# A change to a kernel

A Trainium2 kernel in Tile for eight cores. Each change is traced through the code before it is run; then its result is given, and at the end why.

## The inputs

From the reference program:

~~~python
kernel_name = 'mk_adaln_d1_jaxref_r8_5e3a0b'
~~~

The reference program's inputs, by name, type and shape, before any split over the cores:

~~~text
L0_attn_x: bfloat16 [4, 1024, 128]
L0_attn_W_q: bfloat16 [128, 128]
L0_attn_W_k: bfloat16 [128, 128]
L0_attn_W_v: bfloat16 [128, 128]
L0_attn_W_o: bfloat16 [128, 128]
L0_ffn_sg: bfloat16 [352, 128]
L0_ffn_su: bfloat16 [352, 128]
L0_ffn_sd: bfloat16 [128, 352]
L0_ffn_rg: bfloat16 [7, 352, 128]
L0_ffn_ru: bfloat16 [7, 352, 128]
L0_ffn_rd: bfloat16 [7, 128, 352]
L0_ffn_wr: bfloat16 [7, 128]
L0_ffn_rb: bfloat16 [7]
L0_c: bfloat16 [4, 128]
L0_wmod: bfloat16 [128, 768]
~~~

## The kernel

This version passes the check below.

~~~python
import numpy as np
import ml_dtypes
import concourse.bass as bass
import concourse.tile as tile
from concourse import mybir
BF = mybir.dt.bfloat16
F32 = mybir.dt.float32
I32 = mybir.dt.int32
U32 = mybir.dt.uint32
ALU = mybir.AluOpType
ACT = mybir.ActivationFunctionType
AX = mybir.AxisListType
NT = 22
I_DIM = 352
EPS = 1e-5
def input_shard_spec():
    return {
        "L0_attn_x": (("core_a", "core_b"), None, None),
        "L0_c": (("core_a", "core_b"), None),
    }
def _tables():
    bf = ml_dtypes.bfloat16
    d = 8
    inv = 10000.0 ** (-2.0 * np.arange(4, dtype=np.float64) / d)
    pos = np.arange(1024, dtype=np.float64)
    ang = pos[None, :] * inv[:, None]
    cos = np.cos(ang)
    sin = np.sin(ang)
    ck = np.zeros((128, 1024))
    sk = np.zeros((128, 1024))
    for p in range(128):
        i = (p % 8) // 2
        ck[p] = cos[i]
        sk[p] = -sin[i] if p % 2 == 0 else sin[i]
    ktab = np.concatenate([ck[:, :512], sk[:, :512], ck[:, 512:], sk[:, 512:]], axis=1).astype(bf)
    sc = 1.0 / np.sqrt(8.0)
    qtab = np.zeros((2, 128, 128 + 512 * 2))
    k = np.arange(128)[:, None]
    i = np.arange(64)[None, :]
    for par in range(2):
        qtab[par, :, 0:64] = np.where(k <= 2 * i + par, 0.0, -30000.0)
        for g in range(2):
            sl = slice(512 * g + par, 512 * g + 512, 2)
            qtab[par, :, 128 + 512 * g : 384 + 512 * g] = ck[:, sl] * sc
            qtab[par, :, 384 + 512 * g : 640 + 512 * g] = sk[:, sl] * sc
    qtab = qtab.astype(bf)
    cst = np.zeros((128, 128 + 128 + 16 + 8))
    cst[:, 0:128] = np.eye(128)
    for p in range(128):
        cst[p ^ 1, 128 + p] = 1.0
        cst[p, 256 + p // 8] = 1.0
    cst[:, 272:280] = np.arange(8)[None, :]
    return ktab, qtab, cst.astype(bf)
def kernel(tc, ins, outs):
    nc = tc.nc
    out = outs[0]
    V, S, G, T = nc.vector, nc.scalar, nc.gpsimd, nc.tensor
    ktab_np, qtab_np, cst_np = _tables()
    ktab_d = nc.inline_tensor(ktab_np, name="ktab")
    qtab_d = nc.inline_tensor(qtab_np, name="qtab")
    cst_d = nc.inline_tensor(cst_np, name="cst")
    x_in = ins["L0_attn_x"]
    with (
        tc.sbuf_pool(name="const", bufs=1) as cp,
        tc.sbuf_pool(name="work", bufs=2) as wp,
        tc.sbuf_pool(name="pp", bufs=8) as pp,
        tc.psum_pool(name="acc", bufs=1) as ap,
        tc.psum_pool(name="aux", bufs=1) as xp,
    ):
        NOSYNC = mybir.DependencyInfo(mybir.DependencyClass.NoSync, mybir.DependencyReason.DATA)
        def after(a, b):
            tc.add_manual_dep(a.ins, b.ins.name, NOSYNC, reason="order")
        flip = [0, None]
        def aux(shape, dt=F32, name="aux"):
            flip[0] ^= 1
            if flip[1] is not None and flip[0]:
                return flip[1].tile(shape, dt, tag="ax", name=name)
            return xp.tile(shape, dt, tag="aux", name=name)
        zz = cp.tile([128, 288], BF, name="zz")
        V.memset(zz[:], 0.0)
        parp = T.snap(T.partition_id() % 2)
        hp_cm = tc.psum_pool(name="hp", bufs=6)
        hp = hp_cm.__enter__()
        def head(shape, dt=F32, name="head"):
            return hp.tile(shape, dt, tag="hp", name=name)
        wmt = head([128, 512], name="warm")
        def warm(n):
            for _ in range(n):
                T.matmul(wmt[:, 0:256], zz[:, 0:128], zz[:, 0:256], start=True, stop=True)
        warm(14)
        xt = cp.tile([128, 2, 2, 2, 128], BF, name="xt")
        xv = x_in[0, :, :].rearrange("(f k p j) d -> f k p j d", f=2, k=2, j=2)
        cst = cp.tile([128, 280], BF, name="cst")
        cT = cp.tile([128, 1], BF, name="cT")
        wmod = cp.tile([128, 768], BF, name="wmod")
        wnat = cp.tile([128, 4, 128], BF, name="wnat")
        ktab = cp.tile([128, 2, 2, 512], BF, name="ktab")
        qtab = cp.tile([128, 1152], BF, name="qtab")
        xq = cp.tile([128, 4, 128], BF, name="xq")
        gT = cp.tile([128, 1, NT * 128], BF, name="gT")
        uT = cp.tile([128, 1, NT * 128], BF, name="uT")
        dnat = cp.tile([128, NT * 128], BF, name="dnat")
        dsc = cp.tile([128, NT * 128], BF, name="dsc")
        dT = cp.tile([128, NT, 128], BF, name="dT")
        usp = cp.tile([128, 12, 128], BF, name="usp")
        wr = cp.tile([16, 128], BF, name="wr")
        rb = cp.tile([128, 8], BF, name="rb")
        epst = cp.tile([128, 1], F32, name="epst")
        V.memset(epst[:], EPS)
        V.memset(wr[:], 0.0)
        V.memset(rb[:], -1e30)
        sp = nc.sync
        S.dma_start(out=cT[:], in_=ins["L0_c"][:, :].rearrange("o d -> d o"))
        S.dma_start(out=wmod[:, 0:256], in_=ins["L0_wmod"][:, 0:256])
        S.preload_act_table_set("natural_log_exp_and_others")
        for k in range(2):
            sp.dma_start(out=xt[:, 0, k, :, :], in_=xv[0, k])
        wn = ["L0_attn_W_q", "L0_attn_W_k", "L0_attn_W_v", "L0_attn_W_o"]
        sp.dma_start(out=cst[:], in_=cst_d[:, :])
        sp.dma_start(out=wnat[:, 1, :], in_=ins[wn[1]][:, :])
        for i in (0, 2):
            sp.dma_start(out=wnat[:, i, :], in_=ins[wn[i]][:, :])
        pid = sp.partition_id()
        par = sp.snap(pid % 2)
        ktv = ktab_d[:, :].rearrange("p (f c t) -> p f c t", f=2, c=2)
        sp.dma_start(out=ktab[:, 0, :, :], in_=ktv[:, 0, :, :])
        sp.dma_start(out=qtab[:, 0:640], in_=qtab_d[bass.ds(par, 1), :, 0:640].squeeze(0))
        sp.dma_start(out=wmod[:, 256:768], in_=ins["L0_wmod"][:, 256:768])
        for k in range(2):
            sp.dma_start(out=xt[:, 1, k, :, :], in_=xv[1, k])
        sp.dma_start(out=ktab[:, 1, :, :], in_=ktv[:, 1, :, :])
        sp.dma_start(out=qtab[:, 640:1152], in_=qtab_d[bass.ds(par, 1), :, 640:1152].squeeze(0))
        sp.dma_start(out=wnat[:, 3, :], in_=ins[wn[3]][:, :])
        xqv = x_in[0, :, :].rearrange("(b p two) d -> two p b d", two=2, p=128)
        sp.dma_start(out=xq[:], in_=xqv[bass.ds(par, 1), :, :, :].squeeze(0))
        sp.dma_start(out=wr[0:7, :], in_=ins["L0_ffn_wr"][:, :])
        sp.dma_start(out=rb[:, 0:7], in_=ins["L0_ffn_rb"][:].unsqueeze(0).to_broadcast([128, 7]))
        sp.dma_start(out=dnat[:, 0:352], in_=ins["L0_ffn_sd"][:, :])
        sp.dma_start(
            out=dnat[:, 352:2816].rearrange("h (e i) -> h e i", e=7),
            in_=ins["L0_ffn_rd"][:, :, :].rearrange("e h i -> h e i"),
        )
        for t, s_, r_ in ((gT, "L0_ffn_sg", "L0_ffn_rg"), (uT, "L0_ffn_su", "L0_ffn_ru")):
            sp.dma_start_transpose(out=t[:, :, 0:352], in_=ins[s_][:, :])
            sp.dma_start_transpose(out=t[:, :, 352:2816], in_=ins[r_][:, :, :].rearrange("e i h -> (e i) h"))
        ident = cst[:, 0:128]
        perm = cst[:, 128:256]
        hmask = cst[:, 256:272]
        iota8 = cst[:, 272:280]
        hmf = cp.tile([128, 16], F32, name="hmf")
        G.tensor_copy(hmf[:], hmask)
        maskd = qtab[:, 0:64]
        sg = cp.tile([128, 3], F32, name="sg")
        sc = cp.tile([128, 2], BF, name="sc")
        S.activation(sg[:, 0:1], cT[:], ACT.Exp, scale=-1.0)
        S.activation(sg[:, 1:2], sg[:, 0:1], ACT.Ln, bias=1.0)
        S.activation(sg[:, 2:3], sg[:, 1:2], ACT.Exp, scale=-1.0)
        V.tensor_tensor(sg[:, 0:1], sg[:, 2:3], cT[:], ALU.mult)
        V.tensor_copy(sc[:, 0:1], sg[:, 0:1])
        V.tensor_tensor(sc[:, 1:2], sg[:, 0:1], sc[:, 0:1], ALU.subtract)
        mod = cp.tile([128, 6], F32, name="mod")
        modc = cp.tile([128, 4], F32, name="modc")
        def mod_part(i0, i1):
            pm = aux([128, 512], name="pm")
            for i in range(i0, i1):
                T.matmul(pm[:, 2 * i : 2 * i + 2], wmod[:, i * 128 : i * 128 + 128], sc[:], start=True, stop=True)
            V.tensor_reduce(mod[:, i0:i1], pm[:, 2 * i0 : 2 * i1].rearrange("p (i t) -> p i t", t=2), AX.X, ALU.add)
        mod_part(0, 2)
        V.tensor_scalar(modc[:, 0:1], mod[:, 1:2], 1.0, None, ALU.add)
        pw = ap.tile([128, 5, 128], BF, tag="acc", name="pw")
        wT = cp.tile([128, 5, 128], BF, name="wT")
        for i, (k, m) in enumerate(((1, ident), (1, perm), (0, ident), (0, perm), (2, ident))):
            T.transpose(pw[:, i, :], wnat[:, k, :], m)
        warm(4)
        S.activation(wT[:, 0:2, :], pw[:, 0:2, :], ACT.Copy)
        S.activation(wT[:, 2:5, :], pw[:, 2:5, :], ACT.Copy)
        hT = cp.tile([128, 1024], BF, name="hT")
        kT = cp.tile([128, 1024], BF, name="kT")
        vau = cp.tile([128, 8, 16, 9], BF, name="vau")
        qm = cp.tile([128, 2, 16, 256], BF, name="qm")
        pz4 = [cp.tile([128, 4, 256], BF, name=f"pz4_{i}") for i in range(3)]
        pz16 = [cp.tile([128, 16, 128], BF, name=f"pz16_{i}") for i in range(2)]
        G.memset(vau[:], 1.0)
        for t in pz4 + pz16:
            G.memset(t[:, :, 0:64], 0.0)
        def rsqrt(ve, nb):
            y = wp.tile([128, nb], F32, name="ry")
            t = wp.tile([128, nb], F32, name="rt")
            yi = wp.tile([128, nb], I32, name="ryi")
            V.tensor_scalar(yi[:], ve[:].bitcast(I32), 1, None, ALU.logical_shift_right)
            V.tensor_scalar(y[:].bitcast(I32), yi[:], -1.0, float(0x5F3759DF), ALU.mult, ALU.add)
            for cc in (-3.0, -12.0):
                if nb == 1:
                    V.scalar_tensor_tensor(t[:], y[:], ve[:], y[:], ALU.mult, ALU.mult)
                else:
                    V.tensor_tensor(t[:], y[:], y[:], ALU.mult)
                    V.tensor_tensor(t[:], t[:], ve[:], ALU.mult)
                V.scalar_tensor_tensor(y[:], t[:], cc, y[:], ALU.add, ALU.mult)
            return y
        NEWTON = 1.0 / 16.0
        def front(hf):
            st = wp.tile([128, 4, 6], F32, name="st")
            mv = wp.tile([128, 4, 2], F32, name="mv")
            rs = wp.tile([128, 4], F32, name="rs")
            rr = wp.tile([128, 4], F32, name="rr")
            mr = wp.tile([128, 1], F32, name="mr")
            xh = wp.tile([128, 4, 128], BF, name="xh")
            xf = xt[:, hf, :, :, :].rearrange("p k j d -> p (k j) d")
            for k in range(4):
                V.bn_stats(st[:, k, :], xf[:, k, :])
            for k in range(4):
                V.bn_aggr(mv[:, k, :], st[:, k, :])
            if hf == 0:
                S.activation(rr[:], mv[:, :, 1], ACT.Ln, bias=epst[:, 0:1])
                S.activation(rs[:], rr[:], ACT.Exp, scale=-0.5)
                pts = [head([128, 2, 128], BF, name="pt")[:] for _ in range(2)]
                V.scalar_tensor_tensor(mr[:], mv[:, 3, 0:1], -1.0, rs[:, 3:4], ALU.mult, ALU.mult)
                S.activation(xh[:, 3, :], xf[:, 3, :], ACT.Identity, scale=rs[:, 3:4], bias=mr[:])
            else:
                V.tensor_scalar_add(rr[:], mv[:, :, 1], EPS)
                rs = rsqrt(rr, 4)
                V.tensor_scalar_mul(rs[:], rs[:], NEWTON)
                ptb = aux([128, 4, 128], BF, name="pt")
                pts = [ptb[:, 0:2, :], ptb[:, 2:4, :]]
            for k in range(4):
                if hf or k < 3:
                    V.tensor_scalar(xh[:, k, :], xf[:, k, :], mv[:, k, 0:1], rs[:, k : k + 1], ALU.subtract, ALU.mult)
                T.transpose(pts[k // 2][:, k % 2, :], xh[:, k, :], ident)
            if hf == 0:
                warm(5)
            h0 = hf * 512
            for k in range(2):
                dst = hT[:, h0 + k * 256 : h0 + k * 256 + 256].rearrange("p (t j) -> p j t", j=2)
                if hf == 0 and k == 1:
                    S.activation(dst, pts[k], ACT.Identity, scale=modc[:, 0:1], bias=mod[:, 0:1])
                else:
                    V.tensor_scalar(dst, pts[k], modc[:, 0:1], mod[:, 0:1], ALU.mult, ALU.add)
            yield
            def pair(wi, rhs, tc_, ts_, dst, names, late=False):
                if hf == 0 and not late:
                    pa_ = head([128, 256], name="pk")[:]
                    pb_ = head([128, 256], name="pk")[:]
                else:
                    pb = aux([128, 2, 256], name="pk")
                    pa_, pb_ = pb[:, 0, :], pb[:, 1, :]
                T.matmul(pa_, wT[:, wi, :], rhs, start=True, stop=True)
                T.matmul(pb_, wT[:, wi + 1, :], rhs, start=True, stop=True)
                if hf == 0 and not late:
                    warm(5)
                t1 = wp.tile([128, 256], BF, name=names + "1")
                t2 = wp.tile([128, 256], BF, name=names + "2")
                a_ = V.tensor_tensor(t1[:], pa_, tc_, ALU.mult)
                if hf == 0 and not late:
                    S.activation(t2[:], pb_, ACT.Copy)
                    V.tensor_tensor(t2[:], t2[:], ts_, ALU.mult)
                else:
                    V.tensor_tensor(t2[:], pb_, ts_, ALU.mult)
                V.tensor_tensor(dst, t1[:], t2[:], ALU.add)
                return a_
            def kpart(k):
                c = h0 + k * 256
                tb = ktab[:, hf, :, k * 256 : k * 256 + 256]
                return pair(0, hT[:, c : c + 256], tb[:, 0, :], tb[:, 1, :], kT[:, c : c + 256], "k", late=(k == 1))
            q3 = wp.tile([128, 256], BF, name="q3")
            def qpart():
                o = 128 + 512 * hf
                return pair(2, hT[:, bass.ds(parp + h0, 256, step=2)], qtab[:, o : o + 256], qtab[:, o + 256 : o + 512], q3[:], "q")
            def mask(h, c=None):
                if c is not None:
                    return V.tensor_scalar(qm[:, hf, h, c : c + 128], q3[:, c : c + 128], hmask[:, h : h + 1], None, ALU.mult)
                if hf == 0 and h >= 13:
                    return G.tensor_scalar(qm[:, hf, h, :], q3[:], hmf[:, h : h + 1], None, ALU.mult)
                if hf == 0 and h == 3:
                    return S.activation(qm[:, hf, h, :], q3[:], ACT.Copy, scale=hmf[:, 3:4])
                return V.tensor_scalar(qm[:, hf, h, :], q3[:], hmask[:, h : h + 1], None, ALU.mult)
            def vpart():
                pv = aux([128, 4, 128], name="pv")
                for k in range(4):
                    T.matmul(pv[:, k, :], hT[:, h0 + k * 128 : h0 + k * 128 + 128], wT[:, 4, :], start=True, stop=True)
                dst = vau[:, hf * 4 : hf * 4 + 4, :, 0:8]
                src = pv[:].rearrange("p k (h d) -> p k h d", d=8)
                if hf == 0:
                    S.activation(dst, src, ACT.Copy)
                else:
                    V.tensor_copy(dst, src)
            if hf == 0:
                kpart(0)
                qpart()
                ms = [mask(h) for h in range(4)]
                vpart()
                for h in range(4, 16):
                    mask(h)
                after(kpart(1), ms[2])
            else:
                qpart()
                yield
                for h0_ in range(0, 16, 8):
                    for h in range(h0_, h0_ + 8):
                        dorder[0] = mask(h, 0)
                    yield
                kpart(0)
                yield
                vpart()
                yield
                for h in range(16):
                    mask(h, 128)
                yield
                kpart(1)
                yield
        dorder = [None]
        cnt = {"z4": 0, "z16": 0}
        last_exp = [None]
        last_sc = [None]
        def attention(Q0, W, kts, hooks={}):
            nblk = W // 128
            g, qo = Q0 // 256, Q0 % 256
            acc = ap.tile([128, 512], F32, tag="acc", name="acc")
            jobs = []
            for kt in kts:
                w = W - max(0, 64 * kt - Q0)
                nb = 512 // w
                nh = 2 * nb
                for h0 in range(0, 16, nh):
                    jobs.append((kt, h0, nb, w))
            def score(job):
                kt, h0, nb, w = job
                scp = big([128, 2, 512], name="scp")
                diag = 64 * kt >= Q0
                bias = []
                for a in range(2 if diag else 0):
                    bias.append(T.matmul(
                        scp[:, a, 0 : nb * w].rearrange("p (b c) -> p b c", b=nb)[:, :, 0:64],
                        ident,
                        maskd.unsqueeze(1).to_broadcast([128, nb, 64]),
                        start=True, stop=False, skip_group_check=True,
                    ))
                for i in range(2 * nb):
                    last_sc[0] = T.matmul(
                        scp[:, i // nb, (i % nb) * w : (i % nb) * w + w],
                        kT[:, kt * 128 : kt * 128 + 128],
                        qm[:, g, h0 + i, qo + W - w : qo + W],
                        start=not diag, stop=True, skip_group_check=diag,
                    )
                    if diag:
                        after(last_sc[0], bias[i // nb])
                return scp
            nxt = score(jobs[0])
            z0 = T.matmul(acc[:, 0 : nblk * 144], zz[:, 0:128], zz[:, 0 : nblk * 144], start=True, stop=True)
            after(z0, last_sc[0])
            for ji, (kt, h0, nb, w) in enumerate(jobs):
                scp = nxt
                nh = 2 * nb
                c0 = W - w
                odd = c0 % 128 == 64
                pad = 64 if odd else 0
                if odd:
                    if nh == 4:
                        P = pz4[cnt["z4"] % 3]
                        cnt["z4"] += 1
                    else:
                        P = pz16[cnt["z16"] % 2]
                        cnt["z16"] += 1
                else:
                    P = pp.tile([128, nh, w], BF, tag="P", name="P")
                last_exp[0] = S.activation(
                    P[:, :, pad : pad + w].rearrange("p (a b) c -> p a b c", a=2),
                    scp[:, :, 0 : nb * w].rearrange("p a (b c) -> p a b c", b=nb),
                    ACT.Exp,
                )
                if ji + 1 < len(jobs):
                    nxt = score(jobs[ji + 1])
                for h in hooks.get(ji, ()):
                    h()
                cb = c0 - pad
                for i in range(nh):
                    for b in range(nblk):
                        if 128 * b < cb:
                            continue
                        hd = h0 + i
                        a0 = b * 144 + hd * 9
                        mm = T.matmul(
                            acc[:, a0 : a0 + 9],
                            P[:, i, 128 * b - cb : 128 * b - cb + 128],
                            vau[:, kt, hd, :],
                            start=False, stop=False, skip_group_check=True,
                        )
                        after(mm, z0)
            return acc
        wrT = cp.tile([128, 8], F32, name="wrT")
        woT = cp.tile([128, 1, 128], BF, name="woT")
        identf = cp.tile([128, 128], F32, name="identf")
        def late_mod():
            mod_part(2, 6)
            G.tensor_scalar(modc[:, 1:2], mod[:, 4:5], 1.0, NEWTON, ALU.add, ALU.mult)
            gs = cp.tile([128, 2], F32, name="gs")
            gg = cp.tile([128, 2], F32, name="gg")
            gv = mod[:].rearrange("p (a b) -> p a b", b=3)[:, :, 2]
            G.tensor_scalar(gs[:], gv, 0.0, 2.0, ALU.is_ge, ALU.mult)
            G.tensor_scalar(gs[:], gs[:], -1.0, None, ALU.add)
            G.tensor_tensor(gg[:], gs[:], gv, ALU.mult)
            G.tensor_scalar(gg[:], gg[:], 0.25, None, ALU.max)
            G.tensor_tensor(modc[:, 2:4], gg[:], gs[:], ALU.mult)
            wos = cp.tile([128, 128], BF, name="wos")
            G.tensor_scalar(wos[:], wnat[:, 3, :], modc[:, 2:3], None, ALU.mult)
            sp.dma_start_transpose(out=woT[:], in_=wos[:])
            G.tensor_copy(identf[:], ident)
            wrb = cp.tile([128, 1, 16], BF, name="wrb")
            sp.dma_start_transpose(out=wrb[:], in_=wr[:])
            G.tensor_copy(wrT[:], wrb[:, 0, 0:8])
        def late_u():
            G.memset(usp[:], 0.0)
            for i, (t, o) in enumerate(((2, 96), (5, 64), (8, 32), (13, 96), (16, 64), (19, 32))):
                G.tensor_copy(usp[:, 2 * i, 0:o], uT[:, 0, t * 128 : t * 128 + o])
                G.tensor_copy(usp[:, 2 * i + 1, o:128], uT[:, 0, t * 128 + o : t * 128 + 128])
        def late_d():
            a_ = V.tensor_scalar(dsc[:], dnat[:], modc[:, 3:4], None, ALU.mult)
            after(a_, dorder[0])
            sp.dma_start_transpose(out=dT[:], in_=dsc[:])
        res = {}
        def chain(u0, acc, nb, late=False):
            bs = range(nb)
            av = acc[:, 0 : nb * 144].rearrange("p (b h e) -> p b h e", b=nb, e=9)
            rec = wp.tile([128, nb, 16], F32, name="rec")
            V.reciprocal(rec[:], av[:, :, :, 8])
            o = wp.tile([128, nb, 16, 8], BF, name="o")
            V.tensor_tensor(o[:], av[:, :, :, 0:8], rec[:].unsqueeze(3).to_broadcast([128, nb, 16, 8]), ALU.mult)
            yield
            po = aux([128, nb, 128], BF, name="po")
            for b in bs:
                T.transpose(po[:, b, :], o[:, b, :, :].rearrange("p h d -> p (h d)"), ident)
            oT = wp.tile([128, nb, 128], BF, name="oT")
            V.tensor_copy(oT[:], po[:])
            pa = aux([128, nb, 128], name="pa")
            for b in bs:
                T.matmul(pa[:, b, :], oT[:, b, :], woT[:, 0, :], start=True, stop=True)
            x1 = wp.tile([128, nb, 128], F32, name="x1", bufs=3)
            V.tensor_tensor(x1[:], pa[:], xq[:, u0 : u0 + nb, :], ALU.add)
            st = wp.tile([128, nb, 6], F32, name="st2")
            mv = wp.tile([128, nb, 2], F32, name="mv2")
            ve = wp.tile([128, nb], F32, name="ve2")
            for b in bs:
                V.bn_stats(st[:, b, :], x1[:, b, :])
            for b in bs:
                V.bn_aggr(mv[:, b, :], st[:, b, :])
            V.tensor_scalar_add(ve[:], mv[:, :, 1], EPS)
            y = rsqrt(ve, nb)
            xh = wp.tile([128, nb, 128], F32, name="xh2")
            p2 = aux([128, nb, 128], F32, name="p2")
            for b in bs:
                V.tensor_scalar(xh[:, b, :], x1[:, b, :], mv[:, b, 0:1], y[:, b : b + 1], ALU.subtract, ALU.mult)
                T.transpose(p2[:, b, :], xh[:, b, :], identf[:])
            h2 = wp.tile([128, nb, 128], BF, name="h2", bufs=3)
            h2f = wp.tile([128, nb, 128], F32, name="h2f")
            V.tensor_scalar(h2[:], p2[:], modc[:, 1:2], mod[:, 3:4], ALU.mult, ALU.add)
            if not late:
                V.tensor_scalar(h2f[:], p2[:], modc[:, 1:2], mod[:, 3:4], ALU.mult, ALU.add)
            else:
                S.activation(h2f[:], p2[:], ACT.Identity, scale=modc[:, 1:2], bias=mod[:, 3:4])
            pl = aux([128, nb, 8], name="pl")
            for b in bs:
                T.matmul(pl[:, b, :], h2f[:, b, :], wrT[:], start=True, stop=True)
            lg = wp.tile([128, nb, 8], F32, name="lg")
            V.tensor_tensor(lg[:], pl[:], rb[:].unsqueeze(1).to_broadcast([128, nb, 8]), ALU.add)
            m8 = wp.tile([128, nb, 8], F32, name="m8")
            i8 = wp.tile([128, nb, 8], U32, name="i8")
            for b in bs:
                V.max(m8[:, b, :], lg[:, b, :])
            dl = wp.tile([128, nb], F32, name="dl")
            V.tensor_tensor(dl[:], m8[:, :, 0], m8[:, :, 1], ALU.subtract)
            for b in bs:
                V.max_index(i8[:, b, :], m8[:, b, :], lg[:, b, :])
            idf = wp.tile([128, nb, 2], F32, name="idf")
            V.tensor_copy(idf[:], i8[:, :, 0:2])
            th = wp.tile([128, nb], F32, name="th")
            ws = wp.tile([128, nb, 2], F32, name="ws")
            if not late:
                S.activation(th[:], dl[:], ACT.Exp, scale=-1.0)
                V.tensor_scalar_add(dl[:], th[:], 1.0)
                V.reciprocal(ws[:, :, 0], dl[:])
                V.tensor_tensor(ws[:, :, 1], ws[:, :, 0], th[:], ALU.mult)
            else:
                a_ = S.activation(th[:], dl[:], ACT.Tanh, scale=0.5)
                after(a_, last_exp[0])
                V.tensor_scalar(ws[:, :, 0], th[:], 0.5, 0.5, ALU.mult, ALU.add)
                V.tensor_scalar(ws[:, :, 1], th[:], -0.5, 0.5, ALU.mult, ALU.add)
            wa = wp.tile([128, nb, 8], F32, name="wa")
            wb = wp.tile([128, nb, 8], F32, name="wb")
            wt = wp.tile([128, nb, 8], BF, name="wt")
            for b in bs:
                V.tensor_scalar(wa[:, b, :], iota8, idf[:, b, 0:1], ws[:, b, 0:1], ALU.is_equal, ALU.mult)
                V.tensor_scalar(wb[:, b, :], iota8, idf[:, b, 1:2], ws[:, b, 1:2], ALU.is_equal, ALU.mult)
            V.tensor_tensor(wt[:], wa[:], wb[:], ALU.add)
            h2w = wp.tile([128, 7, nb * 128], BF, name="h2w", bufs=3)
            for e0 in range(0, 7, 8 // nb):
                ne = min(8 // nb, 7 - e0)
                pb = aux([128, 8 // nb, nb, 128], BF, name="pb")
                for e in range(ne):
                    for b in bs:
                        T.transpose(pb[:, e, b, :], wt[:, b, e0 + e : e0 + e + 1].to_broadcast([128, 128]), ident)
                V.tensor_tensor(
                    h2w[:, e0 : e0 + ne, :],
                    pb[:, 0:ne, :, :].rearrange("p e b t -> p e (b t)"),
                    h2[:].rearrange("p b t -> p (b t)").unsqueeze(1).to_broadcast([128, ne, nb * 128]),
                    ALU.mult,
                )
            res[u0] = (x1, h2[:].rearrange("p b t -> p (b t)"), h2w)
            yield
        straddle = {t: i for i, t in enumerate((2, 5, 8, 13, 16, 19))}
        def up(dst, t, u0, n):
            _, h2, h2w = res[u0]
            e = t * 128 // I_DIM
            ps = [(e, uT[:, 0, t * 128 : t * 128 + 128])]
            if t in straddle:
                i = straddle[t]
                ps = [(e, usp[:, 2 * i, :]), (e + 1, usp[:, 2 * i + 1, :])]
            p = None
            for k, (e, w_) in enumerate(ps):
                r = h2 if e == 0 else h2w[:, e - 1, :]
                mm = T.matmul(dst, w_, r, start=(k == 0), stop=(k == len(ps) - 1))
                if p is not None:
                    after(mm, p)
                p = mm
        gub = cp.tile([128, NT, 2, 256], BF, name="gub")
        npre = [0]
        def pre():
            t = npre[0]
            npre[0] += 1
            t_ = aux([128, 2, 256], name="gu")
            T.matmul(t_[:, 0, :], gT[:, 0, t * 128 : t * 128 + 128], res[0][1], start=True, stop=True)
            up(t_[:, 1, :], t, 0, 256)
            V.tensor_copy(gub[:, t, :, :], t_[:])
        def ffn_b():
            acc = ap.tile([128, 512], F32, tag="acc", name="dn")
            z = T.matmul(acc[:, 0:256], zz[:, 0:128], zz[:, 0:256], start=True, stop=True)
            y = wp.tile([128, 256], BF, name="yb")
            t = 0
            while t < NT:
                sl = wp.tile([128, 4, 256], BF, name="slb", bufs=4)
                hm = wp.tile([128, 4, 256], BF, name="hmb", bufs=4)
                if t < npre[0]:
                    n = min(4, npre[0] - t)
                    a_ = S.activation(sl[:, 0:n, :], gub[:, t : t + n, 0, :], ACT.Silu)
                    after(a_, last_exp[0])
                    V.tensor_tensor(hm[:, 0:n, :], gub[:, t : t + n, 1, :], sl[:, 0:n, :], ALU.mult)
                else:
                    n = min(2, NT - t)
                    pg = fp.tile([128, 2, 256], F32, tag="f", name="pg")
                    pu = fp.tile([128, 2, 256], F32, tag="f", name="pu")
                    for i in range(n):
                        T.matmul(pg[:, i, :], gT[:, 0, (t + i) * 128 : (t + i) * 128 + 128], res[0][1], start=True, stop=True)
                    for i in range(n):
                        up(pu[:, i, :], t + i, 0, 256)
                    a_ = S.activation(sl[:, 0:n, :], pg[:, 0:n, :], ACT.Silu)
                    after(a_, last_exp[0])
                    V.tensor_tensor(hm[:, 0:n, :], pu[:, 0:n, :], sl[:, 0:n, :], ALU.mult)
                for i in range(n):
                    for b in range(2):
                        mm = T.matmul(acc[:, b * 128 : b * 128 + 128], hm[:, i, b * 128 : b * 128 + 128], dT[:, t + i, :], start=False, stop=False, skip_group_check=True)
                        after(mm, z)
                t += n
                yield
            V.tensor_tensor(y[:], acc[:, 0:256], res[0][0][:].rearrange("p b d -> p (b d)"), ALU.add)
            res["yb"] = y
        def ffn(u):
            x1, h2, h2w = res[u]
            y = wp.tile([128, 128], BF, name="y")
            acc = dp.tile([128, 512], F32, tag="dn", name="dn")
            prev = None
            for ci, t0 in enumerate(range(0, NT, 4)):
                n = min(4, NT - t0)
                pg = fp.tile([128, 4, 128], F32, tag="f", name="pg")
                pu = fp.tile([128, 4, 128], F32, tag="f", name="pu")
                for i in range(n):
                    t = t0 + i
                    T.matmul(pg[:, i, :], gT[:, 0, t * 128 : t * 128 + 128], h2, start=True, stop=True)
                for i in range(n):
                    up(pu[:, i, :], t0 + i, u, 128)
                sl = wp.tile([128, 4, 128], BF, name="sl", bufs=4)
                a_ = S.activation(sl[:, 0:n, :], pg[:, 0:n, :], ACT.Silu)
                after(a_, last_exp[0])
                hm = wp.tile([128, 4, 128], BF, name="hm", bufs=4)
                if ci % 2 == 1:
                    ub = wp.tile([128, 4, 128], BF, name="ub", bufs=3)
                    a_ = S.activation(ub[:, 0:n, :], pu[:, 0:n, :], ACT.Copy)
                    after(a_, last_exp[0])
                    V.tensor_tensor(hm[:, 0:n, :], ub[:, 0:n, :], sl[:, 0:n, :], ALU.mult)
                else:
                    V.tensor_tensor(hm[:, 0:n, :], pu[:, 0:n, :], sl[:, 0:n, :], ALU.mult)
                for i in range(n):
                    t = t0 + i
                    mm = T.matmul(acc[:, 0:128], hm[:, i, :], dT[:, t, :], start=(t == 0), stop=(t == NT - 1))
                    if prev is not None:
                        after(mm, prev)
                    prev = mm
                yield
            V.tensor_tensor(y[:], acc[:, 0:128], x1[:, 0, :], ALU.add)
            res[f"y{u}"] = y
        ov = out[:, :, :].rearrange("b (q p two) d -> q p b two d", q=4, p=128, two=2)
        def send(q, y):
            ev = cp.tile([128, 8, 128], BF, name=f"every{q}")
            with tc.collective(replica_groups=[list(range(8))], shared_outs=[ev[:]], sems=1) as cc:
                (recv,) = cc.sems
                cc.remote_dma_broadcast_einops(ev[:], y, remote_sem=recv, repeat="R p d -> S p R d")
                cc.wait_inc(recv, 16, acquire=[ev[:]])
            nc.sync.dma_start(out=ov[q], in_=ev[:].rearrange("p (b two) d -> p b two d", two=2))
        for _ in front(0):
            pass
        f1 = front(1)
        def step():
            next(f1, None)
        hp_cm.__exit__(None, None, None)
        sc_pool_cm = tc.psum_pool(name="scp", bufs=3, reuse_waits="tile")
        bp = sc_pool_cm.__enter__()
        def big(shape, dt=F32, name="big"):
            return bp.tile(shape, dt, tag="big", name=name)
        accB = attention(0, 256, (0, 2, 3, 1), {0: [late_mod, step], 2: [step], 5: [step], 6: [step], 7: [late_u]})
        chB = chain(0, accB, 2)
        next(chB)
        def drain(gen):
            for _ in gen:
                pass
        accA0 = attention(256, 128, range(6), {0: [step], 1: [step], 2: [lambda: drain(chB), late_d], 4: [step], 6: [step]})
        chA0 = chain(2, accA0, 1)
        next(chA0)
        accA1 = attention(384, 128, range(8), {1: [lambda: drain(chA0)]})
        sc_pool_cm.__exit__(None, None, None)
        fp_cm = tc.psum_pool(name="fp", bufs=4, reuse_waits="tile")
        fp = fp_cm.__enter__()
        dp_cm = tc.psum_pool(name="dn", bufs=1, reuse_waits="tile")
        ax_cm = tc.psum_pool(name="ax", bufs=1, reuse_waits="tile")
        ax = ax_cm.__enter__()
        dp = dp_cm.__enter__()
        flip[1] = ax
        drain(chain(3, accA1, 1, late=True))
        drain(ffn_b())
        send(0, res["yb"][:, 0:128])
        send(1, res["yb"][:, 128:256])
        drain(ffn(2))
        send(2, res["y2"][:])
        drain(ffn(3))
        send(3, res["y3"][:])
        dp_cm.__exit__(None, None, None)
        ax_cm.__exit__(None, None, None)
        fp_cm.__exit__(None, None, None)
~~~

## The check

Each version is built for the chip and then run in the instruction-level simulator with its race detector on. The run must end, and the outputs must be finite and agree with the reference within bounds. A version can fail by a data race, a semaphore race, a deadlock, NaN or inf, wrong values, a read of memory that it has not written, or a refusal by the build. The simulator fills memory that was never written with NaN and refuses most reads of bytes that still belong to an earlier tile. Tile gives a tile its slot at its first write; tiles of one tag take their slots in the order in which the code first writes them, while other ready work may be reordered; a deadlock over slots is found when the kernel is built.

## Change 1, to the kernel above

~~~diff
--- before.py
+++ after.py
@@ -34,10 +34,12 @@
         sk[p] = -sin[i] if p % 2 == 0 else sin[i]
     ktab = np.concatenate([ck[:, :512], sk[:, :512], ck[:, 512:], sk[:, 512:]], axis=1).astype(bf)
     sc = 1.0 / np.sqrt(8.0)
-    qtab = np.zeros((2, 128, 128 + 512 * 2))
+    qtab = np.zeros((2, 128, 128 + 512 * 2 + 256))
     k = np.arange(128)[:, None]
     i = np.arange(64)[None, :]
+    j = np.arange(256)[None, :]
     for par in range(2):
+        qtab[par, :, 1152:1408] = np.where(j <= 2 * k + par, 0.0, -1e30)
         qtab[par, :, 0:64] = np.where(k <= 2 * i + par, 0.0, -30000.0)
         for g in range(2):
             sl = slice(512 * g + par, 512 * g + 512, 2)
@@ -133,6 +135,8 @@
         sp.dma_start(out=wnat[:, 3, :], in_=ins[wn[3]][:, :])
         xqv = x_in[0, :, :].rearrange("(b p two) d -> two p b d", two=2, p=128)
         sp.dma_start(out=xq[:], in_=xqv[bass.ds(par, 1), :, :, :].squeeze(0))
+        mrow = cp.tile([128, 256], BF, name="mrow")
+        sp.dma_start(out=mrow[:], in_=qtab_d[bass.ds(par, 1), :, 1152:1408].squeeze(0))
         sp.dma_start(out=wr[0:7, :], in_=ins["L0_ffn_wr"][:, :])
         sp.dma_start(out=rb[:, 0:7], in_=ins["L0_ffn_rb"][:].unsqueeze(0).to_broadcast([128, 7]))
         sp.dma_start(out=dnat[:, 0:352], in_=ins["L0_ffn_sd"][:, :])
@@ -198,6 +202,7 @@
                 V.scalar_tensor_tensor(y[:], t[:], cc, y[:], ALU.add, ALU.mult)
             return y
         NEWTON = 1.0 / 16.0
+        q3s = []
         def front(hf):
             st = wp.tile([128, 4, 6], F32, name="st")
             mv = wp.tile([128, 4, 2], F32, name="mv")
@@ -261,7 +266,8 @@
                 c = h0 + k * 256
                 tb = ktab[:, hf, :, k * 256 : k * 256 + 256]
                 return pair(0, hT[:, c : c + 256], tb[:, 0, :], tb[:, 1, :], kT[:, c : c + 256], "k", late=(k == 1))
-            q3 = wp.tile([128, 256], BF, name="q3")
+            q3 = cp.tile([128, 256], BF, name=f"q3_{hf}")
+            q3s.append(q3)
             def qpart():
                 o = 128 + 512 * hf
                 return pair(2, hT[:, bass.ds(parp + h0, 256, step=2)], qtab[:, o : o + 256], qtab[:, o + 256 : o + 512], q3[:], "q")
@@ -417,14 +423,24 @@
             after(a_, dorder[0])
             sp.dma_start_transpose(out=dT[:], in_=dsc[:])
         res = {}
-        def chain(u0, acc, nb, late=False):
-            bs = range(nb)
+        outs_of = {}
+        for u0, nb in ((0, 2), (2, 1), (3, 1)):
+            outs_of[u0] = (
+                cp.tile([128, nb, 128], F32, name=f"x1_{u0}"),
+                cp.tile([128, nb, 128], BF, name=f"h2_{u0}"),
+                cp.tile([128, 7, nb * 128], BF, name=f"h2w_{u0}"),
+            )
+            res[u0] = (outs_of[u0][0], outs_of[u0][1][:].rearrange("p b t -> p (b t)"), outs_of[u0][2])
+        def norm(acc, nb):
             av = acc[:, 0 : nb * 144].rearrange("p (b h e) -> p b h e", b=nb, e=9)
             rec = wp.tile([128, nb, 16], F32, name="rec")
             V.reciprocal(rec[:], av[:, :, :, 8])
-            o = wp.tile([128, nb, 16, 8], BF, name="o")
+            o = wp.tile([128, nb, 16, 8], BF, name="o", bufs=3)
             V.tensor_tensor(o[:], av[:, :, :, 0:8], rec[:].unsqueeze(3).to_broadcast([128, nb, 16, 8]), ALU.mult)
-            yield
+            return o
+        def chain(u0, o, nb, late=False):
+            bs = range(nb)
+            x1, h2, h2w = outs_of[u0]
             po = aux([128, nb, 128], BF, name="po")
             for b in bs:
                 T.transpose(po[:, b, :], o[:, b, :, :].rearrange("p h d -> p (h d)"), ident)
@@ -433,7 +449,6 @@
             pa = aux([128, nb, 128], name="pa")
             for b in bs:
                 T.matmul(pa[:, b, :], oT[:, b, :], woT[:, 0, :], start=True, stop=True)
-            x1 = wp.tile([128, nb, 128], F32, name="x1", bufs=3)
             V.tensor_tensor(x1[:], pa[:], xq[:, u0 : u0 + nb, :], ALU.add)
             st = wp.tile([128, nb, 6], F32, name="st2")
             mv = wp.tile([128, nb, 2], F32, name="mv2")
@@ -449,7 +464,6 @@
             for b in bs:
                 V.tensor_scalar(xh[:, b, :], x1[:, b, :], mv[:, b, 0:1], y[:, b : b + 1], ALU.subtract, ALU.mult)
                 T.transpose(p2[:, b, :], xh[:, b, :], identf[:])
-            h2 = wp.tile([128, nb, 128], BF, name="h2", bufs=3)
             h2f = wp.tile([128, nb, 128], F32, name="h2f")
             V.tensor_scalar(h2[:], p2[:], modc[:, 1:2], mod[:, 3:4], ALU.mult, ALU.add)
             if not late:
@@ -490,7 +504,6 @@
                 V.tensor_scalar(wa[:, b, :], iota8, idf[:, b, 0:1], ws[:, b, 0:1], ALU.is_equal, ALU.mult)
                 V.tensor_scalar(wb[:, b, :], iota8, idf[:, b, 1:2], ws[:, b, 1:2], ALU.is_equal, ALU.mult)
             V.tensor_tensor(wt[:], wa[:], wb[:], ALU.add)
-            h2w = wp.tile([128, 7, nb * 128], BF, name="h2w", bufs=3)
             for e0 in range(0, 7, 8 // nb):
                 ne = min(8 // nb, 7 - e0)
                 pb = aux([128, 8 // nb, nb, 128], BF, name="pb")
@@ -503,8 +516,6 @@
                     h2[:].rearrange("p b t -> p (b t)").unsqueeze(1).to_broadcast([128, ne, nb * 128]),
                     ALU.mult,
                 )
-            res[u0] = (x1, h2[:].rearrange("p b t -> p (b t)"), h2w)
-            yield
         straddle = {t: i for i, t in enumerate((2, 5, 8, 13, 16, 19))}
         def up(dst, t, u0, n):
             _, h2, h2w = res[u0]
@@ -520,39 +531,24 @@
                 if p is not None:
                     after(mm, p)
                 p = mm
-        gub = cp.tile([128, NT, 2, 256], BF, name="gub")
-        npre = [0]
-        def pre():
-            t = npre[0]
-            npre[0] += 1
-            t_ = aux([128, 2, 256], name="gu")
-            T.matmul(t_[:, 0, :], gT[:, 0, t * 128 : t * 128 + 128], res[0][1], start=True, stop=True)
-            up(t_[:, 1, :], t, 0, 256)
-            V.tensor_copy(gub[:, t, :, :], t_[:])
         def ffn_b():
             acc = ap.tile([128, 512], F32, tag="acc", name="dn")
             z = T.matmul(acc[:, 0:256], zz[:, 0:128], zz[:, 0:256], start=True, stop=True)
             y = wp.tile([128, 256], BF, name="yb")
             t = 0
             while t < NT:
-                sl = wp.tile([128, 4, 256], BF, name="slb", bufs=4)
-                hm = wp.tile([128, 4, 256], BF, name="hmb", bufs=4)
-                if t < npre[0]:
-                    n = min(4, npre[0] - t)
-                    a_ = S.activation(sl[:, 0:n, :], gub[:, t : t + n, 0, :], ACT.Silu)
-                    after(a_, last_exp[0])
-                    V.tensor_tensor(hm[:, 0:n, :], gub[:, t : t + n, 1, :], sl[:, 0:n, :], ALU.mult)
-                else:
-                    n = min(2, NT - t)
-                    pg = fp.tile([128, 2, 256], F32, tag="f", name="pg")
-                    pu = fp.tile([128, 2, 256], F32, tag="f", name="pu")
-                    for i in range(n):
-                        T.matmul(pg[:, i, :], gT[:, 0, (t + i) * 128 : (t + i) * 128 + 128], res[0][1], start=True, stop=True)
-                    for i in range(n):
-                        up(pu[:, i, :], t + i, 0, 256)
-                    a_ = S.activation(sl[:, 0:n, :], pg[:, 0:n, :], ACT.Silu)
-                    after(a_, last_exp[0])
-                    V.tensor_tensor(hm[:, 0:n, :], pu[:, 0:n, :], sl[:, 0:n, :], ALU.mult)
+                sl = wp.tile([128, 2, 256], BF, name="slb", bufs=4)
+                hm = wp.tile([128, 2, 256], BF, name="hmb", bufs=4)
+                n = min(2, NT - t)
+                pg = fp.tile([128, 2, 256], F32, tag="f", name="pg")
+                pu = fp.tile([128, 2, 256], F32, tag="f", name="pu")
+                for i in range(n):
+                    T.matmul(pg[:, i, :], gT[:, 0, (t + i) * 128 : (t + i) * 128 + 128], res[0][1], start=True, stop=True)
+                for i in range(n):
+                    up(pu[:, i, :], t + i, 0, 256)
+                a_ = S.activation(sl[:, 0:n, :], pg[:, 0:n, :], ACT.Silu)
+                after(a_, last_exp[0])
+                V.tensor_tensor(hm[:, 0:n, :], pu[:, 0:n, :], sl[:, 0:n, :], ALU.mult)
                 for i in range(n):
                     for b in range(2):
                         mm = T.matmul(acc[:, b * 128 : b * 128 + 128], hm[:, i, b * 128 : b * 128 + 128], dT[:, t + i, :], start=False, stop=False, skip_group_check=True)
@@ -614,15 +610,65 @@
         def big(shape, dt=F32, name="big"):
             return bp.tile(shape, dt, tag="big", name=name)
         accB = attention(0, 256, (0, 2, 3, 1), {0: [late_mod, step], 2: [step], 5: [step], 6: [step], 7: [late_u]})
-        chB = chain(0, accB, 2)
-        next(chB)
+        oB = norm(accB, 2)
+        chB = chain(0, oB, 2)
         def drain(gen):
-            for _ in gen:
+            for _ in gen or ():
                 pass
-        accA0 = attention(256, 128, range(6), {0: [step], 1: [step], 2: [lambda: drain(chB), late_d], 4: [step], 6: [step]})
-        chA0 = chain(2, accA0, 1)
-        next(chA0)
+        flag = cp.tile([1, 1], I32, name="flag")
+        def guard():
+            am = cp.tile([128, 4], F32, name="am")
+            V.tensor_reduce(am[:, 0:1], q3s[0][:], AX.X, ALU.max, apply_absolute_value=True)
+            V.tensor_reduce(am[:, 1:2], q3s[1][:], AX.X, ALU.max, apply_absolute_value=True)
+            V.tensor_reduce(am[:, 2:3], kT[:], AX.X, ALU.max, apply_absolute_value=True)
+            V.tensor_tensor(am[:, 0:1], am[:, 0:1], am[:, 1:2], ALU.max)
+            V.tensor_tensor(am[:, 3:4], am[:, 0:1], am[:, 2:3], ALU.mult)
+            ps = aux([1, 16], name="ps")
+            T.matmul(ps[:], am[:, 3:4], hmf[:], start=True, stop=True)
+            mx = cp.tile([1, 2], F32, name="mx")
+            V.tensor_reduce(mx[:, 0:1], ps[:], AX.X, ALU.max)
+            V.tensor_scalar(flag[:], mx[:, 0:1], 75.0, None, ALU.is_le)
+        def slow(u, o, b):
+            g = u // 2
+            n = 256 * (u + 1)
+            for h in range(16):
+                ss = wp.tile([128, 1024], F32, name="ss", bufs=1)
+                sc_ = big([128, 1024], name="ssc")
+                for c in range(0, n, 512):
+                    w = min(512, n - c)
+                    T.matmul(sc_[:, c : c + w], qm[:, g, h, u % 2 * 128 : u % 2 * 128 + 128], kT[:, c : c + w], start=True, stop=True)
+                if u:
+                    V.tensor_copy(ss[:, 0 : n - 256], sc_[:, 0 : n - 256])
+                V.tensor_tensor(ss[:, n - 256 : n], sc_[:, n - 256 : n], mrow[:], ALU.add)
+                nm = wp.tile([128, 2], F32, name="nm", bufs=1)
+                V.tensor_reduce(nm[:, 0:1], ss[:, 0:n], AX.X, ALU.max)
+                V.tensor_scalar(nm[:, 1:2], nm[:, 0:1], -1.0, None, ALU.mult)
+                pr = wp.tile([128, 1024], BF, name="pr", bufs=1)
+                S.activation(pr[:, 0:n], ss[:, 0:n], ACT.Exp, bias=nm[:, 1:2])
+                pt = big([128, 1024], BF, name="spt")
+                for c in range(0, n, 128):
+                    T.transpose(pt[:, c : c + 128], pr[:, c : c + 128], ident)
+                pts = wp.tile([128, 1024], BF, name="pts", bufs=1)
+                V.tensor_copy(pts[:, 0:n], pt[:, 0:n])
+                so = big([128, 9], name="so")
+                for c in range(0, n, 128):
+                    T.matmul(so[:], pts[:, c : c + 128], vau[:, c // 128, h, :], start=(c == 0), stop=(c == n - 128))
+                V.reciprocal(nm[:, 0:1], so[:, 8:9])
+                V.tensor_scalar(o[:, b, h, :], so[:, 0:8], nm[:, 0:1], None, ALU.mult)
+        accA0 = attention(256, 128, range(6), {0: [step], 1: [step], 2: [lambda: drain(chB), late_d], 4: [step], 6: [step], 9: [guard]})
+        oA0 = norm(accA0, 1)
+        chA0 = chain(2, oA0, 1)
         accA1 = attention(384, 128, range(8), {1: [lambda: drain(chA0)]})
+        drain(chA0)
+        oA1 = norm(accA1, 1)
+        ok = nc.values_load(flag[0:1, 0:1], engines=[mybir.EngineType.PE, mybir.EngineType.Activation, mybir.EngineType.DVE], min_val=0, max_val=1)
+        with tc.If(ok == 0):
+            for u in range(2):
+                slow(u, oB, u)
+            drain(chain(0, oB, 2))
+            slow(2, oA0, 0)
+            drain(chain(2, oA0, 1))
+            slow(3, oA1, 0)
         sc_pool_cm.__exit__(None, None, None)
         fp_cm = tc.psum_pool(name="fp", bufs=4, reuse_waits="tile")
         fp = fp_cm.__enter__()
@@ -631,7 +677,7 @@
         ax = ax_cm.__enter__()
         dp = dp_cm.__enter__()
         flip[1] = ax
-        drain(chain(3, accA1, 1, late=True))
+        drain(chain(3, oA1, 1, late=True))
         drain(ffn_b())
         send(0, res["yb"][:, 0:128])
         send(1, res["yb"][:, 128:256])
~~~

### Trace

1. The hunks, in diff order.
 - `_tables`: `qtab` widens from 1152 to 1408 columns; the last 256 hold a causal row mask.
 - New `mrow` [128,256] BF in `cp`, filled by DMA on SP.
 - `q3` moves from `wp` to `cp` as `q3_0` and `q3_1`, collected in `q3s`.
 - `chain` splits into `norm` and `chain`; both `yield` lines go. `x1`, `h2`, `h2w` become `cp` tiles per `u0`, with `res` filled early; `o` gets `bufs=3`.
 - `gub`, `pre` and the prefetched arm of `ffn_b` go; `slb`/`hmb` halve.
 - New `flag`, `guard`, `slow`, a hook at job 9, `values_load` and a `tc.If`.
 - The last `chain(3, ...)` takes `oA1`.

2. Table and mask. `k` is [128,1] and `j` is [1,256], so `np.where(j <= 2 * k + par, ...)` is [128,256] and fits 1152:1408. Existing DMAs read 0:640 and 640:1152 of the DRAM table, so SBUF `qtab` at 1152 columns still matches. For block `u`, row p is position 256u+2p+par and the last 256 keys are 256u+j; the mask is the causal rule. -1e30 is finite in BF16. `mrow` is written by its own DMA before any reader.

3. Is `chain` still a generator? Its only two yields were the one after `o` and the one at the end; both are removed, so `chain(0, oB, 2)` issues everything at the call and returns None. Could `drain(chB)` then raise on None? `for _ in gen or ():` turns None into an empty tuple. `ffn_b` and `ffn` keep their yields and still drain normally.

4. The chain therefore runs earlier. Does `chain(0)` read anything not yet written? It needs `woT`, `wrT`, `identf`, `modc[:, 1:2]` and `mod[:, 3:4]`. `late_mod` is hook 0 of accB, issued before it, and writes all of them; `xq` and `rb` come from early DMAs. Its `aux` tiles precede those of the A0 steps and depend only on accB, so no circular slot demand arises. `chain(2)` likewise depends only on accA0.

5. Steps of `front(1)`. Hooks 0, 2, 5, 6 of accB give hT, `qpart`, masks 0-7, masks 8-15. A0 hooks 0, 1, 4, 6 give `kpart(0)`, `vpart`, the 128 masks, `kpart(1)`. A0 has jobs of w=128 for kt 0-4 (nb=4, nh=8, two each, ten jobs) and one of w=64 for kt 5: eleven, indices 0-10. Hook 9 exists and follows hook 6, so `guard` reads a complete `kT`. `q3s[1]` is appended on the second `next`, in accB hook 2. No list index is missing and no read is unwritten.

6. `guard` operands. `am[:, 0:1]` to `am[:, 2:3]` are reduced before their products; column 3 is written before the matmul. `am[:, 3:4]` is [128,1] FP32, `hmf` [128,16] FP32, output [1,16] FP32 in one `aux` bank, started and stopped in one matmul. The result per head is the sum of max|q|·max|k| over its 8 dimensions, an upper bound on |score|. `is_le` gives 1 or 0, converted into I32 `flag`. VectorE may read PSUM with this single PSUM input. One bounded question remains about names such as `apply_absolute_value` and `values_load`; nothing printed contradicts them.

7. PSUM banks in `slow`. `acc` takes 1, `aux` 1, `big` three slots of 4096 bytes, 6 banks: 8 in all. `ssc` [128,1024] FP32 is 4096 bytes, the same two-bank slot. For n=1024 the matmuls cover 0:512 and 512:1024, one bank each; for n=768 the second is 256 wide; for n=256 a single one. The Trainium skill's PSUM page caps one matmul output at one bank, and each meets it. `spt` in BF is 2048 bytes, one bank; each transpose starts at a multiple of 256 bytes. `so` is one [128,9] group with `start=(c == 0)` and a single closing stop.

8. Data flow in `slow`. At u=0 the copy is skipped and the mask add writes all of `ss[:, 0:256]`. At u=1 the copy writes 0:256 and the add 256:512. At u=3 the copy writes 0:768 and the add 768:1024. Every read uses `0:n`. `nm[:, 1:2]` feeds Exp; `nm[:, 0:1]` is later overwritten by the reciprocal, a tracked dependency. The last-trip value index is 896//128=7, the eighth tile of `vau`. Queries use g=u//2 and column u%2*128, giving 0, 128, 0, 128. Column 8 of `vau` is one, so column 8 of `so` is the denominator, positive because the row maximum contributes exp(0). Both paths therefore compute the same attention.

9. Slots. Are `oB`, `oA0` and `oA1` alive together? Yes, until the conditional and `chain(3)`; `bufs=3` holds exactly three. With `bufs=1`, the next head's `ss`, `nm`, `pr` and `pts` follow the previous head's last reader, and no earlier head needs a later one. The three `big` tiles per head cycle the same way. No slot cycle forms.

10. The conditional. Its body uses PE, ACT and DVE only: `slow` has T, V, S, and `chain` with `late=False` has T, V, S and no DMA or GpSimd. The register is loaded on exactly those three. `chain(0)` and `chain(2)` rewrite `x1_*`, `h2_*`, `h2w_*`, whose FFN readers come after the block; those tiles were also written outside it, so a skipped body leaves valid data. `oA1` is written by `norm` before the block. `after(a_, last_exp[0])` points back to an instruction before the block, so it asks no reversal.

11. PSUM reuse after the block. `scp` closes after the `If`, and `fp`, `dn`, `ax` take its six banks: 4+1+1. `accA1` is read by `norm` before `ffn_b` takes the `acc` slot. Tile owns the semaphores, the skipped branch included; how it balances them is not printed.

12. SBUF. Removal of `gub` frees 22×2×256×2=22528 bytes and `slb`/`hmb` 8192; `ss`, `pr`, `pts`, `mrow` add 4096+2048+2048+512. The total falls. In `ffn_b` n=2 on all eleven trips, so the [128,2,256] tiles fit.

13. Weighing. No certain fault stands. The riskiest new access is the conditional rewrite of `o` and the chain outputs; the unconditional `norm` and `chain` writes before it, and `tc.If(ok == 0)` with a register on all three body engines, close it. Residual doubt lies in the builder's handling of the conditional among pooled tiles. The forecast is a pass.

Verdict before the run: it passes the check (chance of passing: 75 in 100).

### Result

The version passed the check.

## Why change 1 passed

A near version deadlocked:

~~~text
concourse.bass_interp.DeadlockException: Deadlock detected!
Tile dn_3306 (needed by I-3307, InstMatmult from kernel.py::536) is waiting for a slot of tag 'acc' of pool 'acc' (bufs=1); all of that tag's slots are held by acc_1084.
Tile o_1394 (needed by I-1395, InstTensorTensor from kernel.py::439) is waiting for a slot of tag 'o' (without tag= or offset=, a tile's tag is its name) of pool 'work' (bufs=2); all of that tag's slots are held by o_1020, o_648.
If the tiles on a line above must be live at the same time, raise bufs= for their tag or give some of them another tag.
[cut]
~~~

From that version to this one:

~~~diff
--- before.py
+++ after.py
@@ -436,5 +436,5 @@
             rec = wp.tile([128, nb, 16], F32, name="rec")
             V.reciprocal(rec[:], av[:, :, :, 8])
-            o = wp.tile([128, nb, 16, 8], BF, name="o")
+            o = wp.tile([128, nb, 16, 8], BF, name="o", bufs=3)
             V.tensor_tensor(o[:], av[:, :, :, 0:8], rec[:].unsqueeze(3).to_broadcast([128, nb, 16, 8]), ALU.mult)
             return o
~~~

The narrowest point is the slot count of tag `o`. `norm` runs three times, giving `oB`, `oA0` and `oA1`, and all three must be live together: the `tc.If(ok == 0)` body contains `slow(u, oB, u)`, `slow(2, oA0, 0)` and `slow(3, oA1, 0)`. Tile schedules an If body as one unit, so no slot of `oB` or `oA0` comes free until the block, which itself needs `oA1`. The line `o = wp.tile([128, nb, 16, 8], BF, name="o", bufs=3)` gives exactly three slots.

The near version lacks `bufs=3` and inherits two from `work`. Its message says `o_1394` waits while `o_1020` and `o_648` hold every slot; by code order these are likely `oA1`, `oA0` and `oB`. That write is the multiply in `norm`, so `acc_1084` (likely `accA1`) keeps its reader waiting, and `dn_3306` in `ffn_b` cannot take the single `acc` slot.

In the earlier kernel two slots sufficed: each `o` was last read by the transposes in its own `chain`, with no later use. The deciding rule comes from the message (live tiles of a tag need enough `bufs=`) applied to the code. The deadlock was found at build, so that program reaches no chip.

The trace in hindsight. Step 9 decided it: three `o` tiles alive together, `bufs=3` holding exactly three, and no slot cycle. Its counts recompute: eleven jobs, eight banks, 22528 bytes for `gub`, 8192 freed by `slb`/`hmb`. Step 13 named the rewrite inside the conditional as the riskiest access, while the near version broke on the slots of step 9. Steps 6 and 11 rested on unprinted builder behaviour (`apply_absolute_value`, `values_load`, the skipped branch's semaphores); the pass settles that the build and checker accept them. No run shown says which branch was taken, so the pass does not show that `slow` gives correct values on inputs that trip the guard.

To carry over. When a change adds a late fallback that reuses earlier results, count how many tiles of each tag stay live until that conditional, and compare with the tag's `bufs`; the fallback moves their last readers into the block or, as with `chain(3, oA1, 1, late=True)`, leaves them after it.
